# A change to a kernel

A Trainium2 kernel in raw Bass. Each change is traced through the code before it is run; then its result is given, and at the end why.

## The kernel

This version passes the check below. Parts that the changes do not touch are left out, as marked.

~~~python
from contextlib import ExitStack
import concourse.bass as bass
from concourse import mybir
F32 = mybir.dt.float32
F16 = mybir.dt.float16
BF16 = mybir.dt.bfloat16
ACT = mybir.ActivationFunctionType
ALU = mybir.AluOpType
AX = mybir.AxisListType.X
P = 128
B, N, D = 16, 256, 512
HEADS = 16
DH = D // HEADS
F = 4 * D
TT = N // P
KT = D // P
FT = F // P
HPG = P // DH
GROUPS = HEADS // HPG
QKV_W = 3 * D
EPS = 1e-6
# ... lines 22 to 27 left out
LO_Q, HI_Q, HI_K, LO_K = range(4)
V_SCALE = 16.0
WO_SCALE = 16.0
# ... lines 31 to 34 left out
Y_SCALE = V_SCALE * WO_SCALE
PIECES = [(0, 0), (0, 1), (1, 0), (1, 1)]
MSX_UNIT, MAX_TURN_UNIT = 2, 4
# ... lines 38 to 40 left out
QKV = [[("qkv", n, k) for k in range(KT)] for n in range(4)]
V = [[("v", t, k) for k in range(KT)] for t in range(TT)]
PROJ0, PROJ1 = [[("proj", t, e) for e in range(UNITS)] for t in range(TT)]
FILLER = [QKV[1][0:2], QKV[1][2:4], PROJ1[0:2], PROJ1[2:4],
          PROJ1[4:5], QKV[2][0:2], QKV[2][2:4], PROJ1[5:6],
          QKV[3][0:2], QKV[3][2:4], PROJ1[6:7], PROJ1[7:8],
          V[0][0:3], PROJ0[0:2], V[0][3:4], []]
# ... lines 48 to 55 stand in the diff
HSQ_UNIT = {2: 0, 4: 1, 6: 2}
HSQ_AT = {2: (3,), 4: (4,), 5: (5,), 8: (6,), 9: (7,)}
SUMS_BEFORE = {0: [("h", n) for n in range(1, UNITS)], 7: [("q", n) for n in range(1, 5)],
# ... lines 59 to 71 stand in the diff
def nth(b, per, k):
    return b * per + k
def tile_no(t):
    return TT - t
def live(b):
    return b is not None and not (isinstance(b, int) and b < 0)
def stages(i):
    if not isinstance(i, int):
        return i - 2, i - 1, i, i + 1, i + 2
    return tuple(b if 0 <= b < B else None for b in range(i - 2, i + 3))
def first(b):
    return isinstance(b, int) and b == 0
def filler(i, h):
# ... lines 85 to 96 stand in the diff
    if isinstance(i, int):
        return sum(len(turn_uses(j)) for j in range(-2, i))
    return (i - 1) * FULL + turn_base(1)
def turn(i, use):
    return turn_base(i) + turn_uses(i if isinstance(i, int) else 1).index(use)
def adaln_ffn_kernel(nc, x, xT, condT, w_emb, b_emb, g_norm, g_qk, w_qkv, w_out, w_fcT, w_projT, out):
    with ExitStack() as ctx:
# ... lines 104 to 111 left out
        wo_hi = sb("wo_hi", [P, KT, D], F16)
        wo_lo = sb("wo_lo", [P, KT, D], F16)
        fc_t = sb("fc_t", [P, KT, F], F16)
        proj_t = sb("proj_t", [P, FT, D], F16)
# ... lines 116 to 118 left out
        half = sb("half", [P, HEADS])
# ... lines 120 to 136 left out
        colsum = sb("colsum", [P, D])
        xT_sb = sb("xT_sb", [P, KT, N])
        xtok = sb("xtok", [P, TT, D])
        xres = sb("xres", [P, TT, D])
        junk = sb("junk", [P, D], BF16)
        ssx = sb("ssx", [P, TT])
        msx = sb("msx", [P, TT])
        rx = sb("rx", [P, TT])
# ... lines 145 to 148 left out
        rqk = sb("rqk", [P, 2, HEADS])
        qkn = sb("qkn", [P, 2, D])
# ... lines 151 to 167 left out
        xn1 = sb("xn1", [P, TT, D])
# ... lines 169 to 181 left out
        res = sb("res", [P, D])
        u = xT_sb
        emb_raw = stk[:, :, :, :].rearrange("p h a n -> p (h a n)").bitcast(F32)
        fc_raw = fc_t[:, :, :].rearrange("p k n -> p (k n)").bitcast(F32)
        hs_raw = hs[:, :, :, :].rearrange("p a u n -> p (a u n)").bitcast(F32)
        proj_raw = proj_t[:, :, :].rearrange("p k n -> p (k n)").bitcast(F32)
# ... lines 188 to 194 stand in the diff
        T = bank("T")
        FB = [bank("F0"), bank("F1")]
        YT = [T, FB[1]]
        SB = [bank("SA"), bank("SB")]
# ... lines 199 to 207 left out
        ld_xtok = sem("ld_xtok")
# ... lines 209 to 222 left out
        wq_l = sem("wq_l")
        wo_i = sem("wo_i")
        wo_h = sem("wo_h")
        s_abs = sem("s_abs")
        s_tot = sem("s_tot")
        s_gam = sem("s_gam")
# ... lines 229 to 242 left out
        ssx_r = sem("ssx_r")
# ... lines 244 to 264 left out
        msx_r = sem("msx_r")
# ... lines 266 to 270 left out
        ssq_r = sem("ssq_r")
        qkn_r = sem("qkn_r")
# ... lines 273 to 280 left out
        rx_r = sem("rx_r")
        rqk_r = sem("rqk_r")
# ... lines 283 to 285 left out
        x_t = x.rearrange("b (t p) f -> b p t f", p=P)
        out_t = out.rearrange("b (t p) f -> b p t f", p=P)
        def run(engine, iteration, qkv_weights, first_weights, last_weights):
            iteration(-2)
            qkv_weights()
            iteration(-1)
            first_weights()
            iteration(0)
            last_weights()
            iteration(1)
            iteration(2)
            with engine.Fori(3, B - 2) as i:
                iteration(i)
            iteration(B - 2)
            iteration(B - 1)
            iteration(B)
            iteration(B + 1)
        def piece_bank(b, n):
            return SB[n - 2] if first(b) and n >= 2 else QB[n % 2]
        def nothing():
# ... lines 306 to 309 left out
        def _(sp):
            for dst, src in ((cond_sb[:, :, :], condT.rearrange("(k p) b -> p k b", p=P)),
                             (bemb_sb[:, :], b_emb), (gn_sb[:, :], g_norm), (gqk_sb[:, :], g_qk)):
                sp.dma_start(dst, src).then_inc(ld_const, 16)
            for k in range(KT):
                sp.dma_start(emb_raw[:, k * 2 * D:(k + 1) * 2 * D], w_emb[k * P:(k + 1) * P, :]).then_inc(ld_emb[k], 16)
            def fc_weights(ks):
                for k in ks:
                    sp.dma_start(ffn_raw[0][k], w_fcT[k * P:(k + 1) * P, :]).then_inc(ld_fc[k], 16)
            def proj_weights(ks):
# ... lines 320 to 336 stand in the diff
                    if live(pre - 1):
                        sp.wait_ge(xlo_r, nth(pre - 1, KT, KT))
# ... lines 339 to 347 stand in the diff
                if late is not None:
                    sp.wait_ge(out_r, nth(late, TT, TT))
                    sp.dma_start(out_t[late], xres[:, :, :]).then_inc(st_out, 16)
                if ffn is not None:
                    if live(ffn - 1):
                        sp.wait_ge(st_out, nth(ffn - 1, 16, 16))
                    sp.dma_start(xres[:, :, :], x_t[ffn]).then_inc(ld_xres, 16)
                if qkv is not None:
                    sp.wait_ge(unturned, turn(i, ("piece", 3)) + 1)
                    if att is not None:
                        sp.wait_ge(s_done, nth(att, HEADS, HEADS))
                    else:
                        sp.wait_ge(emb_done, 1)
                    for j in range(HPG):
                        src, dst = slice(DH * j, DH * j + DH), slice(GROUPS * j, GROUPS * j + GROUPS)
                        for w in range(2):
                            sp.dma_start(stk[0:DH, dst, w, :], qkT[src, :, HI_Q + w, :]).then_inc(dma_stk[j], 16)
                        for c, first in ((1, LO_Q), (2, HI_Q)):
                            sp.dma_start(stk[DH * c:DH * c + DH, dst, :, :], qkT[src, :, first:first + 3:2, :]
                                         ).then_inc(dma_stk[j], 16)
            iteration(-2)
            for w in range(3):
# ... lines 370 to 376 stand in the diff
            with sp.Fori(3, B - 2) as i:
                iteration(i)
            for i in range(B - 2, B + 2):
                iteration(i)
            sp.wait_ge(st_out, nth(B - 1, 16, 16))
        @block.gpsimd
        def _(pool):
# ... lines 384 to 389 left out
            pool.memset(half[:, :], -0.5).then_inc(c_pool, 1)
            pool.memset(magic[:, :], MAGIC).then_inc(c_pool, 1)
            pool.memset(sq[:, :, :, DH:DH + 1], EPS * QKV_SCALE ** 2).then_inc(c_pool, 1)
# ... lines 393 to 398 left out
            def iteration(i):
                late, ffn, att, qkv, pre = stages(i)
                if ffn is not None:
                    for t in range(TT):
                        pool.wait_ge(var1_r, nth(ffn, TT, t + 1))
                        pool.tensor_tensor(rs1[:, t:t + 1], var1[:, t:t + 1], half[:, 0:1], ALU.pow
                                           ).then_inc(rs1_r, 1)
                def add_h(n):
# ... lines 407 to 409 left out
                    pool.tensor_tensor(acc[:, 0, :], hg[:, 0, :] if n == 1 else acc[:, 0, :], hg[:, n, :], ALU.add
                                       ).then_inc(sumh_r, 1)
                def add_q(n):
# ... lines 413 to 415 left out
                    pool.tensor_tensor(acc[:, 1, :], hq[:, 0, :] if n == 1 else acc[:, 1, :], hq[:, n, :], ALU.add
                                       ).then_inc(sumq_r, 1)
                if ffn is not None:
                    if live(ffn - 1):
# ... lines 420 to 426 left out
                for h in range(HEADS):
                    if ffn is not None and att is not None:
                        for kind, n in SUMS_BEFORE.get(h, []):
                            if kind == "h":
# ... lines 431 to 444 stand in the diff
            run(pool, iteration, nothing, first_weights, nothing)
        @block.tensor
        def _(pe):
# ... lines 448 to 450 left out
            for k in range(KT):
                pe.wait_ge(ld_emb[k], 16)
                for n in range(2):
                    mm = pe.matmul(FB[n][0:B, :], cond_sb[:, k, :], w_emb_sb[:, k, n * D:(n + 1) * D],
# ... lines 455 to 461 left out
            def weight_sums(w):
                pe.wait_ge(s_abs, 4 * (w + 1))
                pe.matmul(FB[w][:, 0:4], ones[:, :], parts[:, w, :], start=True, stop=True).then_inc(s_tot, 1)
# ... lines 465 to 470 left out
            def split_mm(dst, x_hi, x_lo, w_hi, w_lo, first, last):
                pe.matmul(dst, x_hi, w_hi, start=first, stop=False)
                pe.matmul(dst, x_hi, w_lo, start=False, stop=False)
                return pe.matmul(dst, x_lo, w_hi, start=False, stop=last)
            def qkv_mm(dst, t, n, k):
                return split_mm(dst, xn_hi[:, k, t * P:(t + 1) * P], xn_lo[:, k, t * P:(t + 1) * P],
                                wq_hi[:, k, n * D:(n + 1) * D], wq_lo[:, k, n * D:(n + 1) * D],
                                k == 0, k == KT - 1)
            def iteration(i):
                late, ffn, att, qkv, pre = stages(i)
                def open_turn(use):
                    before = turn(i, use)
                    if not (isinstance(before, int) and before == 0):
                        pe.wait_ge(unturned, before)
                def value_proj(t, k):
                    if k == 0 and first(qkv):
                        pe.wait_ge(wq_l, 3)
                    if k == 0:
                        pe.wait_ge(qkn_r, nth(qkv, 4, (1 if first(qkv) else 3) + t))
# ... lines 490 to 515 left out
                def group_max(g):
                    if g == 0:
                        pe.wait_ge(qkhi_r, nth(att, 4, 4))
                        pe.wait_ge(vlo_r, nth(att, TT, TT))
                        if live(att - 1):
                            pe.wait_ge(o_r, nth(att - 1, GROUPS, GROUPS))
                        if ffn is not None and live(ffn - 1):
                            pe.wait_ge(res_r, nth(ffn - 1, TT, 1))
                        elif ffn is not None:
                            pe.wait_ge(s_gam, 3)
# ... lines 526 to 538 left out
                def scores(h):
                    if h < GROUPS:
                        pe.wait_ge(dma_stk[h], nth(att, 16 * ROW_COPIES, 16 * ROW_COPIES))
                    if h == 0:
                        pe.wait_ge(dma_m, nth(att, 16, 16))
                        if isinstance(att, int) and att == 0:
# ... lines 545 to 553 left out
                def values(h):
# ... lines 555 to 558 left out
                    if j == 0 and (g > 0 or live(att - 1)):
# ... lines 560 to 569 left out
                def heads_turn(g):
                    pe.wait_ge(o_r, nth(att, GROUPS, g + 1))
                    open_turn(("heads", g))
# ... lines 573 to 575 left out
                def between(item):
                    kind, n, c = item
                    if kind == "qkv" and qkv is not None:
# ... lines 579 to 581 left out
                        if c == 0:
                            if first(qkv):
                                pe.wait_ge(wq_l, w + 1)
# ... lines 585 to 591 left out
                    if kind == "proj" and ffn is not None:
                        if isinstance(ffn, int) and ffn == 0:
# ... lines 594 to 598 left out
                    if kind == "v" and qkv is not None:
                        value_proj(n, c)
                if ffn is not None:
                    pe.wait_ge(unturned, turn_base(i) - 1)
                    if isinstance(ffn, int) and ffn == 0:
                        pe.wait_ge(wo_h, 2)
                    for t, k in [(0, k) for k in range(KT - 1)] + [(1, 0), (0, KT - 1)] + [(1, k) for k in range(1, KT)]:
# ... lines 606 to 611 left out
                        mm = split_mm(SB[t][:, :], oT_hi[:, k, t * P:(t + 1) * P], oT_lo[:, k, t * P:(t + 1) * P],
                                      wo_hi[:, k, :], wo_lo[:, k, :], k == 0, k == KT - 1)
# ... lines 614 to 634 left out
                for n in range(UNITS):
# ... lines 636 to 650 left out
                        group_max(3)
                    if n == MAX_TURN_UNIT and att is not None:
                        pe.wait_ge(max_r, nth(att, HEADS, HEADS))
                        open_turn(("max", 0))
# ... lines 655 to 667 stand in the diff
                        weight_sums(0)
                    for item in filler(i, h):
# ... lines 670 to 676 stand in the diff
                        for k in range(KT):
                            mm = pe.transpose(T[:, k * P:(k + 1) * P], qkn[:, n % 2, k * P:(k + 1) * P], ident[:, :])
                        mm.then_inc(turned, 1)
                    if kind == "rms" and pre is not None:
                        pe.wait_ge(rx_r, nth(pre, 1, 1))
                        open_turn(("rms", 0))
                        for t in range(TT):
                            mm = pe.matmul(T[:, t * P:(t + 1) * P], rx[:, t:t + 1].to_broadcast([P, P]),
                                           ident[:, :], start=True, stop=True)
                        mm.then_inc(turned, 1)
                    if kind == "heads" and att is not None:
                        heads_turn(n)
                    if kind == "stats" and ffn is not None:
# ... lines 690 to 696 left out
                for item in END:
                    if isinstance(item, tuple):
                        if not first(qkv):
                            between(item)
                    elif att is not None:
                        values(item)
                if att is not None:
                    heads_turn(GROUPS - 1)
# ... lines 705 to 719 stand in the diff
                act.wait_ge(s_thr, 2 * (w + 1))
                act.wait_ge(s_abs, 4 * w + 4)
                act.activation(ffn_raw[w][k], ffn_raw[w][k], ACT.Identity, bias=magic[:, 0:1],
                               scale=inv[:, w:w + 1]).then_inc(s_round, 1)
            def iteration(i):
                late, ffn, att, qkv, pre = stages(i)
                if qkv is not None:
                    act.wait_ge(cur_s_r, nth(qkv, 1, 1))
                    if live(qkv - 1):
                        act.wait_ge(vproj_done, nth(qkv - 1, TT, TT))
                    act.wait_ge(unturned, turn(i - 1, ("rms", 0)) + 1)
# ... lines 731 to 736 stand in the diff
                        act.activation(xn1[:, t, :], SB[t][:, :], ACT.Identity, bias=nb1[:, t:t + 1],
                                       scale=rs1[:, t:t + 1]).then_inc(xn1_r, 1)
                if ffn is not None:
                    for t in range(TT):
                        act.wait_ge(turned, turn(i, ("y", t)) + 1)
                        if live(ffn - 1) and t == 0:
# ... lines 743 to 745 left out
                if pre is not None:
                    act.wait_ge(ld_xtok, nth(pre, 16, 16))
                    if live(pre - 1):
                        act.wait_ge(msx_r, nth(pre - 1, 1, 1))
                    for t in range(TT):
                        if t or live(pre - 1):
                            act.wait_ge(ssx_r, nth(pre, TT, t) if t else nth(pre - 1, TT, TT))
                        act.activation(junk[:, :], xtok[:, t, :], ACT.Square, accum_out=ssx[:, t:t + 1]
                                       ).then_inc(ssx_r, 1)
                if ffn is not None:
                    act.preload_act_table(ACT.Gelu)
# ... lines 757 to 766 stand in the diff
                            act.wait_ge(hlo_r, nth(ffn - 1, UNITS, UNITS))
                            act.wait_ge(sumh_r, nth(ffn - 1, UNITS - 1, UNITS - 1))
                        act.activation(hg[:, n, :], FB[(n + 1) % 2][:, :], ACT.Gelu, scale=g_fc16[:, 0:1]
                                       ).then_inc(gelu_r, 1)
                        act.wait_ge(gelu_r, nth(ffn, UNITS, n + 1))
                        if live(ffn - 1) and n == 0:
                            act.wait_ge(proj_done, nth(ffn - 1, TT, TT))
                        act.activation(hs[:, 0, n, :], hg[:, n, :], ACT.Identity, scale=g_inv[:, 0:1]
                                       ).then_inc(hhi_r, 1)
                        if att is None:
                            square_hidden(ffn, n)
# ... lines 778 to 787 stand in the diff
                        act.activation(src, src, ACT.Exp, scale=LOGIT_SCALE).then_inc(p32_r, 1)
                        if h > BEHIND:
                            act.wait_ge(pv_done, nth(att, HEADS, h - BEHIND))
                        elif live(att - 1):
                            act.wait_ge(pv_done, nth(att - 1, HEADS, HEADS))
                        act.wait_ge(p32_r, nth(att, HEADS, h + 1))
                        act.activation(p_hi[:, h % (BEHIND + 1), :, :].rearrange("p k n -> p (k n)"), src, ACT.Copy
                                       ).then_inc(phi_r, 1)
# ... lines 796 to 802 stand in the diff
                    if qkv is not None and h in square_at(qkv):
                        n = square_at(qkv)[h]
                        act.wait_ge(qk_done, nth(qkv, 4, n + 1))
                        if n >= 2 or live(qkv - 1):
                            act.wait_ge(ssq_r, nth(qkv, 4, n - 1) if n >= 2 else nth(qkv - 1, 4, 3 + n))
                        act.activation(sq[:, n % 2, :, 0:DH],
                                       piece_bank(qkv, n)[:, :].rearrange("p (h d) -> p h d", h=HEADS),
# ... lines 810 to 816 stand in the diff
                        if n == 0 and live(qkv - 1):
                            for j in range(HPG):
                                act.wait_ge(dma_stk[j], nth(qkv - 1, 16 * ROW_COPIES, 16 * ROW_COPIES))
                        act.activation(qkT[:, :, (HI_Q, HI_K)[w], t * P:(t + 1) * P], T[:, :].rearrange("p (k n) -> p k n", k=KT),
                                       ACT.Identity, scale=g_k[:, 0:1] if w else 1.0).then_inc(qkhi_r, 1)
                    if kind == "heads" and att is not None:
# ... lines 823 to 829 left out
            def square_hidden(b, n):
                if live(b - 1) and n == 0:
                    act.wait_ge(sumq_r, nth(b - 1, UNITS - 1, UNITS - 1))
                act.activation(hq[:, n, :], hg[:, n, :], ACT.Square).then_inc(hsq_r, 1)
            def value_hi(b, t):
                act.wait_ge(vproj_done, nth(b, TT, t + 1))
                if live(b - 1):
                    act.wait_ge(pv_done, nth(b - 1, HEADS, HEADS))
                act.activation(v_hi[:, t, :, 0:DH], QB[t][:, :].rearrange("p (h d) -> p h d", h=HEADS),
                               ACT.Copy, scale=V_SCALE / QKV_SCALE).then_inc(vhi_r, 1)
            def heads_hi(i, att, g):
                act.wait_ge(turned, turn(i, ("heads", g)) + 1)
                if live(att - 1) and g == 0:
# ... lines 843 to 858 stand in the diff
                dve.tensor_scalar(mod_a[:, k, :], PV[:, k * B:(k + 1) * B], bemb_sb[:, k:k + 1],
                                  gn_sb[:, k:k + 1], ALU.add, ALU.mult).then_inc(s_mod, 1)
                dve.tensor_scalar(mod_s[:, k, :], PV[:, (KT + k) * B:(KT + k + 1) * B],
                                  bemb_sb[:, KT + k:KT + k + 1], None, ALU.add).then_inc(s_mod, 1)
            dve.wait_ge(s_mod, 2 * KT)
            def wq_low(w):
                dve.wait_ge(wq_h, w + 1)
# ... lines 866 to 872 stand in the diff
                dve.tensor_scalar(dst, ffn_raw[w][k], MAGIC, 1.0, ALU.subtract, ALU.min).then_inc(s_cut, 1)
                dve.wait_ge(s_cut, 4 * w + k + 1)
                dve.tensor_scalar(dst, dst, -1.0, None, ALU.max).then_inc(s_tern, 1)
            def magnitude(w):
                dve.wait_ge(s_tot, w + 1)
                dve.tensor_reduce(gam[:, w:w + 1], FB[w][:, 0:4], AX, ALU.add).then_inc(s_gam, 1)
                dve.wait_ge(s_gam, 2 * w + 1)
                dve.tensor_scalar(gam[:, w:w + 1], gam[:, w:w + 1], 1.0 / (D * F), None, ALU.mult
                                  ).then_inc(s_gam, 1)
                dve.wait_ge(s_gam, 2 * w + 2)
                dve.tensor_scalar(den[:, w:w + 1], gam[:, w:w + 1], EPS, None, ALU.add).then_inc(s_thr, 1)
# ... lines 884 to 886 left out
            def out_weights(step):
                if step == "add":
                    dve.wait_ge(ld_wo, 16)
                    for k in range(KT):
                        blk = wo_raw[:, k * D + k * P:k * D + (k + 1) * P]
                        dve.tensor_tensor(blk, blk, ident[:, :], ALU.add).then_inc(wo_i, 1)
                if step == "lo":
                    dve.wait_ge(wo_h, 1)
                    dve.scalar_tensor_tensor(wo_lo[:, :, :].rearrange("p k n -> p (k n)"), wo_raw, WO_SCALE,
                                             wo_hi[:, :, :].rearrange("p k n -> p (k n)"), ALU.mult, ALU.subtract
                                             ).then_inc(wo_h, 1)
            def proj_magnitude():
                magnitude(1)
                dve.tensor_scalar(g_fc16[:, :], gam[:, 0:1], 1.0 / XN_SCALE, None, ALU.mult).then_inc(s_gam, 1)
                dve.reciprocal(g_inv[:, :], gam[:, 0:1]).then_inc(s_gam, 1)
                dve.scalar_tensor_tensor(g_both[:, :], gam[:, 0:1], -1.0, gam[:, 1:2], ALU.mult, ALU.mult
                                         ).then_inc(s_gam, 1)
            def last_weights():
                dve.wait_ge(s_gam, 7)
            def input_lo(b, k):
# ... lines 907 to 909 left out
                dve.scalar_tensor_tensor(xn_lo[:, k, :], u[:, k, :], cur_s[:, k:k + 1], xn_hi[:, k, :],
                                         ALU.add, ALU.subtract).then_inc(xlo_r, 1)
            def value_lo(b, t):
                dve.wait_ge(vhi_r, nth(b, TT, t + 1))
                dve.scalar_tensor_tensor(v_lo[:, t, :, :], QB[t][:, :].rearrange("p (h d) -> p h d", h=HEADS),
                                         V_SCALE / QKV_SCALE, v_hi[:, t, :, 0:DH], ALU.mult, ALU.subtract).then_inc(vlo_r, 1)
# ... lines 916 to 923 left out
            def norm_stats(b, t):
# ... lines 925 to 930 left out
                dve.tensor_scalar(var1[:, t:t + 1], mv[:, t, 1:2], 1.0 / XN_SCALE ** 2,
                                  EPS * (Y_SCALE / XN_SCALE) ** 2, ALU.mult, ALU.add).then_inc(var1_r, 1)
            def norm_bias(b, t):
                dve.wait_ge(rs1_r, nth(b, TT, t + 1))
                dve.scalar_tensor_tensor(nb1[:, t:t + 1], mv[:, t, 0:1], -1.0, rs1[:, t:t + 1],
                                         ALU.mult, ALU.mult).then_inc(nb1_r, 1)
# ... lines 937 to 941 left out
            def heads_out(att, g):
                dve.wait_ge(pv_done, nth(att, HEADS, HPG * (g + 1)))
                pv = PV[:, 0:TT * HPG * VW].rearrange("p (t j w) -> p t j w", t=TT, j=HPG)
                if g or live(att - 1):
# ... lines 946 to 948 left out
                dve.tensor_tensor(o_sb[:, g % 2, :, :].rearrange("p t (j d) -> p t j d", j=HPG), pv[:, :, :, 0:DH],
                                  rden[:, :, :].unsqueeze(3).to_broadcast([P, TT, HPG, DH]), ALU.mult
# ... lines 951 to 954 left out
            def result(b, t):
# ... lines 956 to 958 left out
                if t == 0 or live(b - 1):
                    dve.wait_ge(out_r, nth(b, TT, 1) if t == 0 else nth(b - 1, TT, TT))
                dve.scalar_tensor_tensor(res[:, :], colsum[:, :], c1[:, t:t + 1], FB[t][:, :],
                                         ALU.mult, ALU.subtract).then_inc(res_r, 1)
            def residual(b, t):
# ... lines 964 to 966 left out
                dve.scalar_tensor_tensor(xres[:, t, :], res[:, :], c2[:, t:t + 1], xres[:, t, :],
                                         ALU.mult, ALU.add).then_inc(out_r, 1)
            def iteration(i):
                late, ffn, att, qkv, pre = stages(i)
                if qkv is not None:
                    if live(qkv - 1):
                        dve.wait_ge(xlo_r, nth(qkv - 1, KT, KT))
                    dve.tensor_scalar(cur_s[:, :], mod_s[:, :, bass.ds(qkv, 1)].rearrange("p k o -> p (k o)"),
                                      XQ_SCALE, None, ALU.mult).then_inc(cur_s_r, 1)
                if pre is not None:
                    if live(pre - 1):
                        dve.wait_ge(unturned, turn(i - 1, ("rms", 0)) + 1)
                    dve.tensor_scalar(cur_a[:, :], mod_a[:, :, bass.ds(pre, 1)].rearrange("p k o -> p (k o)"),
                                      XQ_SCALE, None, ALU.mult).then_inc(cur_a_r, 1)
# ... lines 981 to 986 left out
                    norm_stats(ffn, 0)
                maxes((2,))
                if ffn is not None:
# ... lines 990 to 995 stand in the diff
                if ffn is not None:
                    y_lo(i, ffn, 0)
                maxes((6,))
                if ffn is not None:
                    y_lo(i, ffn, 1)
                maxes((7,))
# ... lines 1002 to 1010 stand in the diff
                            input_lo(qkv, k)
                    if n == MAX_TURN_UNIT and att is not None:
                        dve.wait_ge(turned, turn(i, ("max", 0)) + 1)
                        if live(att - 1):
                            dve.wait_ge(dma_m, nth(att - 1, 16, 16))
                        dve.tensor_scalar(mrow[0:HEADS, :], T[0:HEADS, 0:N], -1.0, None, ALU.mult
                                          ).then_inc(unturned, 1)
                    if ffn is not None:
# ... lines 1019 to 1027 stand in the diff
                    if att is not None and h % HPG == BEHIND - 1 and h > HPG:
                        heads_out(att, h // HPG - 1)
                    if att is not None:
                        dve.wait_ge(phi_r, nth(att, HEADS, h + 1))
                        if h > BEHIND or live(att - 1):
                            dve.wait_ge(pv_done, nth(att, HEADS, h - BEHIND) if h > BEHIND else
                                        nth(att - 1, HEADS, HEADS))
# ... lines 1035 to 1055 stand in the diff
                        n = square_at(qkv)[h]
                        dve.wait_ge(qsq_r, nth(qkv, 4, n + 1))
                        if n >= 2 or live(qkv - 1):
                            dve.wait_ge(rqk_r, nth(qkv, 4, n - 1) if n >= 2 else nth(qkv - 1, 4, 3 + n))
                        dve.tensor_reduce(ssq[:, n % 2, :], sq[:, n % 2, :, :], AX, ALU.add).then_inc(ssq_r, 1)
                    if qkv is not None and h in norm_at(qkv):
                        n = norm_at(qkv)[h]
                        dve.wait_ge(rqk_r, nth(qkv, 4, n + 1))
                        dve.tensor_tensor(qkn[:, n % 2, :].rearrange("p (h d) -> p h d", h=HEADS),
# ... lines 1065 to 1071 stand in the diff
                        src = T[:, :].rearrange("p (k n) -> p k n", k=KT)
                        hi, lo = (qkT[:, :, s, t * P:(t + 1) * P] for s in ((HI_Q, LO_Q), (HI_K, LO_K))[w])
                        if w:
                            dve.scalar_tensor_tensor(lo, src, g_k[:, 0:1], hi, ALU.mult, ALU.subtract
                                                     ).then_inc(unturned, 1)
                        else:
                            dve.tensor_tensor(lo, src, hi, ALU.subtract).then_inc(unturned, 1)
                    if kind == "rms" and pre is not None:
                        dve.wait_ge(turned, turn(i, ("rms", 0)) + 1)
                        dve.wait_ge(cur_a_r, nth(pre, 1, 1))
                        dve.wait_ge(ld_xT, nth(pre, 16, 16))
                        for k in range(KT):
                            dve.scalar_tensor_tensor(u[:, k, :], xT_sb[:, k, :], cur_a[:, k:k + 1], T[:, 0:N],
                                                     ALU.mult, ALU.mult).then_inc(u_r if k < KT - 1 else unturned, 1)
                    if kind == "stats" and ffn is not None:
                        dve.wait_ge(turned, turn(i, ("stats", 0)) + 1)
                        if live(ffn - 1):
                            dve.wait_ge(c_r, nth(ffn - 1, 2, 2))
                        dve.tensor_scalar(st[:, :, :].rearrange("p s t -> p (s t)"), T[:, 0:2 * TT], 1.0 / F, None,
                                          ALU.mult).then_inc(unturned, 1)
                        dve.wait_ge(unturned, turn(i, ("stats", 0)) + 1)
                        dve.tensor_tensor(st2[:, :], st[:, 0, :], st[:, 0, :], ALU.mult).then_inc(st2_r, 1)
                        dve.wait_ge(st2_r, nth(ffn, 1, 1))
                        dve.scalar_tensor_tensor(var2[:, :], st[:, 1, :], EPS, st2[:, :], ALU.add, ALU.subtract
                                                 ).then_inc(var2_r, 1)
                    if h == FOLD_AT and ffn is not None:
                        dve.wait_ge(sumh_r, nth(ffn, UNITS - 1, UNITS - 1))
                        dve.wait_ge(sumq_r, nth(ffn, UNITS - 1, UNITS - 1))
                        dve.tensor_tensor(accf[:, :, :], acc[:, :, 0:N], acc[:, :, N:2 * N], ALU.add
                                          ).then_inc(fold_r, 1)
                    if h == STAT_AT and ffn is not None:
                        dve.wait_ge(rs2_r, nth(ffn, 1, 1))
                        dve.tensor_scalar(c1[:, :], st[:, 0, :], g_inv[:, 0:1], None, ALU.mult).then_inc(c_r, 1)
                        dve.tensor_scalar(c2[:, :], rs2[:, :], g_both[:, 0:1], None, ALU.mult).then_inc(c_r, 1)
# ... lines 1106 to 1117 left out
            run(dve, iteration, nothing, nothing, last_weights)
def kernel(x, cond_2048, L0_cond_W_emb, L0_cond_b_emb, L0_cond_g_norm, L0_cond_W_qkv, L0_cond_g_q, L0_cond_g_k,
# ... lines 1120 to 1141 left out
    args = [nc.dram_tensor(k, a.shape, mybir.dt.from_np(a.dtype), kind="ExternalInput").ap()
            for k, a in arrays.items()]
    out = nc.dram_tensor("out", (B, N, D), F32, kind="ExternalOutput").ap()
# ... lines 1145 to 1147 left out
~~~

## The check

Each version is built for the chip and then run in the instruction-level simulator with its race detector on. The run must end, and the outputs must be finite and agree with the reference within bounds. A version can fail by a data race, a semaphore race, a deadlock, NaN or inf, wrong values, a read of memory that it has not written, or a refusal by the build. The simulator fills memory that was never written with NaN and refuses most reads of bytes that still belong to an earlier tile. The race detector takes semaphore waits and drains, with what follows from them, as order. Queue order serves between TensorE's matmuls and transposes, except in the row-tile case below; on another engine it does not order a compute instruction's write after an earlier compute instruction's read, whatever the distance. It also counts as data races, when nothing orders them, two engines on one PSUM bank and 32-partition quadrant, reads included; two matmuls from different row tiles of one tiling mode into one bank and quadrant; and two Pool instructions in which different Q7 cores both read or both write the same 16 partitions, the cores being counted from each operand's start partition. A wait on an engine's compute instruction covers its earlier compute instructions. Most reads of SBUF or PSUM bytes last written under another tensor's name are refused, padding included.

## Change 1, to the kernel above

~~~diff
--- before.py
+++ after.py
@@ -48,8 +48,9 @@
 END = V[1][0:1] + [HEADS - 2] + V[1][1:2] + [HEADS - 1] + V[1][2:4]
 SQUARE_AT = {0: 0, 2: 1, 7: 2, 10: 3}
 NORM_AT = {3: 0, 5: 1, 9: 2, 12: 3}
-FIRST_FILLER = {0: QKV[1], 1: QKV[2], 2: QKV[3], 5: V[0][0:2], 6: V[0][2:4], 9: V[1][0:2], 10: V[1][2:4]}
-FIRST_SQUARE_AT, FIRST_NORM_AT = {0: 0, 1: 1, 4: 2, 6: 3}, {3: 0, 5: 1, 7: 2, 9: 3}
+FIRST_FILLER = {1: QKV[1], 2: QKV[2], 3: QKV[3], 5: V[0][0:2], 7: V[0][2:4], 9: V[1][0:2], 11: V[1][2:4]}
+FIRST_SQUARE_AT, FIRST_NORM_AT = {0: 0, 1: 1, 2: 2, 3: 3}, {2: 0, 4: 1, 6: 2, 9: 3}
+FIRST_TURN_AT, FIRST_RMS_AT = {0: ("rms", 0), 4: ("piece", 0), 6: ("piece", 1), 8: ("piece", 2), 10: ("piece", 3)}, 0
 TURN_AT = {4: ("piece", 0), 6: ("heads", 0), 7: ("piece", 1), 8: ("rms", 0), 10: ("heads", 1),
            11: ("piece", 2), 12: ("stats", 0), 13: ("piece", 3), 14: ("heads", 2)}
 FOLD_AT, RMS_AT, RS2_AT, STAT_AT, OUT1_AT = 11, 3, 12, 14, 15
@@ -59,13 +60,14 @@
                10: [("q", n) for n in range(5, 8)]}
 SUMS_AFTER_LOW = 3
 MAGIC = 1.5 * 2.0 ** 23
-WO_AT = {9: "add", 10: "hi", 14: "lo"}
-FC_ABS_AT, FC_SUM_AT = {0: 1, 2: 2, 5: 3}, 12
-FC_ROUND_UNIT = {0: 0, 1: 1, 2: 2, 3: 3}
-PROJ_ABS_UNIT, PROJ_ABS_AT, PROJ_SUM_AT = {4: 0, 5: 1}, {1: 2, 3: 3}, 5
-PROJ_ROUND_AT = {7: 0, 9: 1, 11: 2, 13: 3}
-FC_AT, PROJ_AT = {1: 0, 2: 1, 5: 2, 6: 3}, {8: 0, 10: 1, 12: 2, 14: 3}
-WQ_LOW_UNIT = 2
+WO_LOW_UNIT = 5
+FC_ABS_AT, FC_SUM_AT = {0: 1, 1: 2, 2: 3}, 7
+PROJ_ABS_AT, PROJ_ABS_ORDER = {7: 0, 9: 1}, (0, 1, 3, 2)
+PROJ_SUM_UNIT = 5
+PROJ_ROUND_AT = {2: 0, 4: 1, 6: 2, 9: 3}
+FC_FIRST_UNIT = 6
+FC_AT, PROJ_AT = {1: 1, 3: 2, 5: 3}, {6: 0, 8: 1, 11: 2, 13: 3}
+WQ_LOW_UNIT = {0: 0, 2: 1, 3: 2}
 COLSUM_AT = 1
 def place(h):
     return h % HPG * GROUPS + h // HPG
@@ -85,12 +87,16 @@
     return FIRST_FILLER.get(h, []) if isinstance(i, int) and i < 0 else FILLER[h]
 def square_at(b):
     return FIRST_SQUARE_AT if first(b) else SQUARE_AT
+def turn_at(i):
+    return FIRST_TURN_AT if isinstance(i, int) and i == -1 else TURN_AT
+def rms_at(i):
+    return FIRST_RMS_AT if isinstance(i, int) and i == -1 else RMS_AT
 def norm_at(b):
     return FIRST_NORM_AT if first(b) else NORM_AT
 def turn_uses(i):
     _, ffn, att, qkv, pre = stages(i)
     runs = {"y": ffn, "stats": ffn, "max": att, "heads": att, "piece": qkv, "rms": pre}
-    uses = [("y", 0), ("y", 1), ("max", 0)] + [TURN_AT[slot] for slot in sorted(TURN_AT)] + [("heads", 3)]
+    uses = [("y", 0), ("y", 1), ("max", 0)] + [turn_at(i)[slot] for slot in sorted(turn_at(i))] + [("heads", 3)]
     return [use for use in uses if runs[use[0]] is not None]
 FULL = len(turn_uses(1))
 def turn_base(i):
@@ -188,7 +194,7 @@
         hg_raw = hg[:, :, :].rearrange("p u n -> p (u n)")
         hq_raw = hq[:, :, :].rearrange("p u n -> p (u n)")
         wq_raw = [fc_raw[:, 0:F], fc_raw[:, F:2 * F], hs_raw[:, 0:F]]
-        wo_raw = hg_raw[:, F:2 * F]
+        wo_raw = fc_raw[:, 0:F]
         ffn_raw = [[proj_raw[:, 0:F], proj_raw[:, F:2 * F], hs_raw[:, F:2 * F], hg_raw[:, 0:F]],
                    [hq_raw[:, 0:F], hq_raw[:, F:2 * F], hs_raw[:, 0:F], hg_raw[:, F:2 * F]]]
         QB = [bank("QA"), bank("QB")]
@@ -320,17 +326,17 @@
                 for k in ks:
                     if k == 2:
                         sp.wait_ge(wq_l, 3)
-                    if k == 3:
-                        sp.wait_ge(wo_h, 2)
                     sp.dma_start(ffn_raw[1][k].rearrange("p (k n) -> p k n", k=KT),
                                  w_projT[k * KT * P:(k + 1) * KT * P, :].rearrange("(k p) n -> p k n", p=P)
                                  ).then_inc(ld_proj[k], 16)
+            def input_tokens(b):
+                if live(b - 1):
+                    sp.wait_ge(ssx_r, nth(b - 1, TT, TT))
+                sp.dma_start(xtok[:, :, :], x_t[b]).then_inc(ld_xtok, 16)
             def iteration(i):
                 late, ffn, att, qkv, pre = stages(i)
-                if pre is not None:
-                    if live(pre - 1):
-                        sp.wait_ge(ssx_r, nth(pre - 1, TT, TT))
-                    sp.dma_start(xtok[:, :, :], x_t[pre]).then_inc(ld_xtok, 16)
+                if pre is not None and not (isinstance(i, int) and i == 0):
+                    input_tokens(pre)
                 if isinstance(i, int) and i == -1:
                     fc_weights((0, 1))
                 if pre is not None:
@@ -339,9 +345,11 @@
                     sp.dma_start(xT_sb[:, :, :], xT[pre]).then_inc(ld_xT, 16)
                 if isinstance(i, int) and i == -1:
                     fc_weights((2, 3))
+                    sp.wait_ge(wq_l, 1)
                     sp.dma_start(wo_raw.rearrange("p (k n) -> p k n", k=KT),
                                  w_out.rearrange("(k p) n -> p k n", p=P)).then_inc(ld_wo, 16)
-                    proj_weights((0, 1, 2))
+                    proj_weights(PROJ_ABS_ORDER)
+                    input_tokens(pre + 1)
                 if att is not None:
                     sp.wait_ge(unturned, turn(i, ("max", 0)) + 1)
                     sp.dma_start(stk[MROW:MROW + 1, :, 0, :], mrow[0:HEADS, :]).then_inc(dma_m, 16)
@@ -370,7 +378,6 @@
                 sp.dma_start(wq_raw[w].rearrange("p (k n) -> p k n", k=KT),
                              w_qkv[:, w * D:(w + 1) * D].rearrange("(k p) n -> p k n", p=P)).then_inc(ld_wq[w], 16)
             iteration(-1)
-            proj_weights((3,))
             iteration(0)
             iteration(1)
             iteration(2)
@@ -431,14 +438,14 @@
                                 add_h(n)
                             else:
                                 add_q(n)
+                    if h == rms_at(i) and pre is not None:
+                        pool.wait_ge(msx_r, nth(pre, 1, 1))
+                        pool.tensor_tensor(rx[:, :], msx[:, :], half[:, 0:TT], ALU.pow).then_inc(rx_r, 1)
                     if qkv is not None and h in square_at(qkv):
                         n = square_at(qkv)[h]
                         pool.wait_ge(ssq_r, nth(qkv, 4, n + 1))
                         pool.tensor_tensor(rqk[:, n % 2, :], ssq[:, n % 2, :], half[:, :], ALU.pow
                                            ).then_inc(rqk_r, 1)
-                    if h == RMS_AT and pre is not None:
-                        pool.wait_ge(msx_r, nth(pre, 1, 1))
-                        pool.tensor_tensor(rx[:, :], msx[:, :], half[:, 0:TT], ALU.pow).then_inc(rx_r, 1)
                     if h == RS2_AT and ffn is not None:
                         pool.wait_ge(var2_r, nth(ffn, 1, 1))
                         pool.tensor_tensor(rs2[:, :], var2[:, :], half[:, 0:TT], ALU.pow).then_inc(rs2_r, 1)
@@ -655,13 +662,13 @@
                         for t in range(TT):
                             mm = pe.transpose(T[0:HEADS, t * P:(t + 1) * P], rowmax[:, t, :], ident[:, :])
                         mm.then_inc(turned, 1)
+                        if isinstance(i, int) and i == 0:
+                            weight_sums(1)
                 for item in QKV[0]:
                     between(item)
                 for h in range(HEADS):
                     if att is not None:
                         scores(h)
-                    if isinstance(i, int) and i == 0 and h == PROJ_SUM_AT:
-                        weight_sums(1)
                     if isinstance(i, int) and i == 1 and h == COLSUM_AT:
                         column_sums()
                     if isinstance(i, int) and i == -1 and h == FC_SUM_AT:
@@ -670,7 +677,7 @@
                         between(item)
                     if att is not None and h >= BEHIND:
                         values(h - BEHIND)
-                    kind, n = TURN_AT.get(h, (None, 0))
+                    kind, n = turn_at(i).get(h, (None, 0))
                     if kind == "piece" and qkv is not None:
                         pe.wait_ge(qkn_r, nth(qkv, 4, n + 1))
                         open_turn(("piece", n))
@@ -705,15 +712,16 @@
             run(pe, iteration, nothing, nothing, nothing)
         @block.scalar
         def _(act):
-            def qkv_weights():
-                for w in range(3):
+            def qkv_weights(ws):
+                for w in ws:
                     act.wait_ge(ld_wq[w], 16)
                     act.activation(wq_hi[:, :, w * D:(w + 1) * D], wq_raw[w].rearrange("p (k n) -> p k n", k=KT),
                                    ACT.Identity, scale=WQ_SCALE).then_inc(wq_h, 1)
             def magnitudes(w, k):
+                done = 4 * w + (PROJ_ABS_ORDER.index(k) if w else k)
                 act.wait_ge((ld_fc, ld_proj)[w][k], 16)
-                if w or k:
-                    act.wait_ge(s_abs, 4 * w + k)
+                if done:
+                    act.wait_ge(s_abs, done)
                 act.activation(acc[:, :, :].rearrange("p s n -> p (s n)").bitcast(BF16), ffn_raw[w][k], ACT.Abs,
                                accum_out=parts[:, w, k:k + 1]).then_inc(s_abs, 1)
             def rounded(w, k):
@@ -731,6 +739,16 @@
                     for k in range(KT):
                         act.activation(xn_hi[:, k, :], u[:, k, :], ACT.Identity, bias=cur_s[:, k:k + 1]
                                        ).then_inc(xhi_r, 1)
+                if isinstance(i, int) and i == -1:
+                    qkv_weights((2,))
+                if isinstance(i, int) and i == 0:
+                    magnitudes(1, PROJ_ABS_ORDER[2])
+                    magnitudes(1, PROJ_ABS_ORDER[3])
+                    for k in range(4):
+                        rounded(0, k)
+                    act.wait_ge(wo_i, KT)
+                    act.activation(wo_hi[:, :, :].rearrange("p k n -> p (k n)"), wo_raw, ACT.Identity,
+                                   scale=WO_SCALE).then_inc(wo_h, 1)
                 if ffn is not None:
                     for t in range(TT):
                         act.wait_ge(nb1_r, nth(ffn, TT, t + 1))
@@ -757,10 +775,6 @@
                 if isinstance(i, int) and i == -1:
                     magnitudes(0, 0)
                 for n in range(UNITS):
-                    if isinstance(i, int) and i == 0 and n in FC_ROUND_UNIT:
-                        rounded(0, FC_ROUND_UNIT[n])
-                    if isinstance(i, int) and i == 0 and n in PROJ_ABS_UNIT:
-                        magnitudes(1, PROJ_ABS_UNIT[n])
                     if ffn is not None:
                         act.wait_ge(fc_done, nth(ffn, UNITS, n + 1))
                         if live(ffn - 1) and n == 0:
@@ -778,10 +792,6 @@
                         elif n in HSQ_UNIT:
                             square_hidden(ffn, HSQ_UNIT[n])
                 for h in range(HEADS):
-                    if isinstance(i, int) and i == -1 and WO_AT.get(h) == "hi":
-                        act.wait_ge(wo_i, KT)
-                        act.activation(wo_hi[:, :, :].rearrange("p k n -> p (k n)"), wo_raw, ACT.Identity,
-                                       scale=WO_SCALE).then_inc(wo_h, 1)
                     if att is not None:
                         act.wait_ge(s_done, nth(att, HEADS, h + 1))
                         src = SB[h % 2][:, :]
@@ -796,7 +806,7 @@
                         if ffn is not None:
                             for n in HSQ_AT.get(h, ()):
                                 square_hidden(ffn, n)
-                    if isinstance(i, int) and i == 0 and h in PROJ_ABS_AT:
+                    if isinstance(i, int) and i == -1 and h in PROJ_ABS_AT:
                         magnitudes(1, PROJ_ABS_AT[h])
                     if isinstance(i, int) and i == 0 and h in PROJ_ROUND_AT:
                         rounded(1, PROJ_ROUND_AT[h])
@@ -810,7 +820,7 @@
                                        ACT.Square, scale=DH ** -0.5).then_inc(qsq_r, 1)
                     if isinstance(i, int) and i == -1 and h in FC_ABS_AT:
                         magnitudes(0, FC_ABS_AT[h])
-                    kind, n = TURN_AT.get(h, (None, 0))
+                    kind, n = turn_at(i).get(h, (None, 0))
                     if kind == "piece" and qkv is not None:
                         t, w = PIECES[n]
                         act.wait_ge(turned, turn(i, ("piece", n)) + 1)
@@ -843,16 +853,20 @@
                     act.wait_ge(y_done, nth(att - 1, TT, TT))
                 act.activation(oT_hi[:, g, :], T[:, 0:N], ACT.Copy).then_inc(ohi_r, 1)
             act.wait_ge(s_gk, 1)
-            run(act, iteration, qkv_weights, nothing, lambda: act.wait_ge(s_gam, 7))
+            run(act, iteration, lambda: qkv_weights((0, 1)), nothing, lambda: act.wait_ge(s_gam, 7))
         @block.vector
         def _(dve):
             dve.wait_ge(ld_const, 64)
             dve.wait_ge(c_pool, C_POOL)
             dve.tensor_tensor(g_k[:, :], gqk_sb[:, 0:1], gqk_sb[:, 1:2], ALU.mult).then_inc(s_gk, 1)
             dve.tensor_scalar(bemb_sb[:, 0:KT], bemb_sb[:, 0:KT], 1.0, None, ALU.add).then_inc(s_bemb, 1)
+            def mean_square(b):
+                dve.wait_ge(ssx_r, nth(b, TT, TT))
+                dve.tensor_scalar(msx[:, :], ssx[:, :], 1.0 / D, EPS, ALU.mult, ALU.add).then_inc(msx_r, 1)
             dve.wait_ge(emb_done, 1)
             for n in range(2):
                 dve.tensor_copy(xn1[0:B, n, :], FB[n][0:B, :]).then_inc(emb_copied, 1)
+            mean_square(0)
             dve.wait_ge(s_bemb, 1)
             dve.wait_ge(emb_turned, 1)
             for k in range(KT):
@@ -866,7 +880,6 @@
                 dve.scalar_tensor_tensor(wq_lo[:, :, w * D:(w + 1) * D], wq_raw[w].rearrange("p (k n) -> p k n", k=KT),
                                          WQ_SCALE, wq_hi[:, :, w * D:(w + 1) * D], ALU.mult, ALU.subtract
                                          ).then_inc(wq_l, 1)
-            wq_low(0)
             def ternary(w, k):
                 dst = fc_t[:, k, :] if w == 0 else proj_t[:, 4 * k:4 * k + 4, :].rearrange("p k n -> p (k n)")
                 dve.wait_ge(s_round, 4 * w + k + 1)
@@ -990,6 +1003,8 @@
                     norm_bias(ffn, 0)
                     norm_stats(ffn, 1)
                 maxes((3,))
+                if isinstance(i, int) and i == 0:
+                    out_weights("add")
                 if ffn is not None:
                     norm_bias(ffn, 1)
                 maxes((4, 5))
@@ -1002,9 +1017,14 @@
                 if late is not None:
                     result(late, 0)
                 for n in range(UNITS):
-                    if isinstance(i, int) and i == -1 and n == WQ_LOW_UNIT:
-                        wq_low(1)
-                        wq_low(2)
+                    if isinstance(i, int) and i == -1 and n in WQ_LOW_UNIT:
+                        wq_low(WQ_LOW_UNIT[n])
+                    if isinstance(i, int) and i == 0 and n == PROJ_SUM_UNIT:
+                        proj_magnitude()
+                    if isinstance(i, int) and i == 0 and n == WO_LOW_UNIT:
+                        out_weights("lo")
+                    if isinstance(i, int) and i == 0 and n == FC_FIRST_UNIT:
+                        ternary(0, 0)
                     maxes(MAX_BEFORE_LOW[n])
                     if n == INPUT_LOW_UNIT and qkv is not None:
                         for k in range(KT):
@@ -1019,9 +1039,8 @@
                         dve.wait_ge(hhi_r, nth(ffn, UNITS, n + 1))
                         dve.scalar_tensor_tensor(hs[:, 1, n, :], hg[:, n, :], g_inv[:, 0:1], hs[:, 0, n, :],
                                                  ALU.mult, ALU.subtract).then_inc(hlo_r, 1)
-                    if n == MSX_UNIT and pre is not None:
-                        dve.wait_ge(ssx_r, nth(pre, TT, TT))
-                        dve.tensor_scalar(msx[:, :], ssx[:, :], 1.0 / D, EPS, ALU.mult, ALU.add).then_inc(msx_r, 1)
+                    if n == MSX_UNIT and pre is not None and not first(pre):
+                        mean_square(pre)
                 if late is not None:
                     residual(late, 0)
                 for h in range(HEADS):
@@ -1035,21 +1054,17 @@
                         dve.tensor_tensor(p_lo[:, h % (BEHIND + 1), :, :],
                                           SB[h % 2][:, :].rearrange("p (k n) -> p k n", k=TT),
                                           p_hi[:, h % (BEHIND + 1), :, :], ALU.subtract).then_inc(plo_r, 1)
-                    if isinstance(i, int) and i == -1 and h in WO_AT:
-                        out_weights(WO_AT[h])
                     if isinstance(i, int) and i == -1 and h == FC_SUM_AT:
                         magnitude(0)
                     if isinstance(i, int) and i == 0 and h in FC_AT:
                         ternary(0, FC_AT[h])
-                    if isinstance(i, int) and i == 0 and h == PROJ_SUM_AT:
-                        proj_magnitude()
                     if isinstance(i, int) and i == 0 and h in PROJ_AT:
                         ternary(1, PROJ_AT[h])
                     if isinstance(i, int) and i == 1 and h == COLSUM_AT:
                         dve.wait_ge(s_cs, 1)
                         dve.tensor_copy(colsum[:, :], FB[0][:, :]).then_inc(s_cs, 1)
                         dve.wait_ge(s_cs, 2)
-                    kind, n = TURN_AT.get(h, (None, 0))
+                    kind, n = turn_at(i).get(h, (None, 0))
                     if kind == "heads" and att is not None:
                         heads_lo(att, n)
                     if qkv is not None and h in square_at(qkv):
@@ -1065,7 +1080,7 @@
                                           piece_bank(qkv, n)[:, :].rearrange("p (h d) -> p h d", h=HEADS),
                                           rqk[:, n % 2, :].unsqueeze(2).to_broadcast([P, HEADS, DH]), ALU.mult
                                           ).then_inc(qkn_r, 1)
-                    kind, n = TURN_AT.get(h, (None, 0))
+                    kind, n = turn_at(i).get(h, (None, 0))
                     if kind == "piece" and qkv is not None:
                         t, w = PIECES[n]
                         dve.wait_ge(qkhi_r, nth(qkv, 4, n + 1))
~~~

### Trace

1. The diff in order:
- `FIRST_FILLER`, `FIRST_SQUARE_AT` and `FIRST_NORM_AT` get new slots; `FIRST_TURN_AT`/`FIRST_RMS_AT` are new. These touch the QA, QB, SA, SB and T banks, `sq`, `ssq`, `rqk`, `qkn`.
- `WO_AT` goes; the FC and PROJ slots move; `WQ_LOW_UNIT` becomes a map.
- `turn_at`, `rms_at` and `turn_uses` renumber the turns of i=-1.
- `wo_raw` moves from `hg_raw[:, F:2 * F]` to `fc_raw[:, 0:F]`.
- SP: the `wo_h` wait is dropped, `input_tokens` is added, `wq_l` 1 is awaited before the w_out load, and projection loads run 0, 1, 3, 2.
- Pool: the rms pow comes before the rqk pow.
- PE: `weight_sums(1)` moves to the max turn.
- ACT: `qkv_weights((2,))`, magnitudes, roundings and the `wo_hi` copy move.
- DVE: `mean_square(0)` moves early; `wq_low`, `out_weights`, `proj_magnitude` and `ternary(0, 0)` move.

2. Turn numbering. `stages(-1)` gives qkv=0, pre=1 and the rest None. The uses become rms, piece 0 to 3 at slots 0, 4, 6, 8, 10: five, as before. PE, ACT and DVE all take `turn_at(i)`. At slot 0 the rms turn needs `rx_r` for block 1, from Pool at h=0 ahead of its rqk work; Pool needs `msx_r`, from DVE unit 2. No cycle appears there.

3. Early `mean_square(0)`. It waits for `ssx_r` 2, which ACT gives in `iteration(-2)` from the first xtok load. In `iteration(-2)` DVE skips it through `not first(pre)`, so `msx_r` is counted once for block 0. In i=-1, `mean_square(1)` follows at unit 2. This closes.

4. SP. `input_tokens(2)` in i=-1 waits for `ssx_r` 4, so the reads of block 1 are finished, and i=0 skips its own call. The w_out load overwrites `wq_raw[0]`; `wq_l` 1 follows `wq_low(0)`, which waited for `wq_h` 1, so both readers are done. Projection piece 2 keeps its `wq_l` 3 wait. Closed.

5. Magnitudes. `done` is 4, 5, 6, 7 for pieces 0, 1, 3, 2. The two calls at slots 7 and 9 and the two at the start of i=0 make `s_abs` 8, which `weight_sums(1)` awaits. `magnitude(1)` follows at DVE unit 5. PE writes FB[1] there after waiting for `max_r` 16. The counts agree.

6. First-block square and norm slots. Squares are at h = 0, 1, 2, 3, norms at 2, 4, 6, 9. DVE, at each h, runs the reduce branch (`h in square_at(qkv)`) first and the norm branch (`h in norm_at(qkv)`) after it. `ssq` and `rqk` have two slots, `n % 2`. The DVE stream for block 0 is therefore: h=0 reduce 0; h=1 reduce 1; h=2 reduce 2, then norm 0; h=3 reduce 3; h=4 norm 1; h=6 norm 2; h=9 norm 3.

7. Can the `ssq` slots be overwritten early? Reduce 2 waits for `rqk_r` nth(0, 4, 1) = 1, so Pool has finished reading slot 0. Reduce 3 waits for 2. `sq` slots: ACT's square 2 waits for `ssq_r` 1 and square 3 for 2. These hold.

8. Can the `rqk` slots be overwritten early? Pool's lines are `pool.wait_ge(ssq_r, nth(qkv, 4, n + 1))` and the pow into `rqk[:, n % 2, :]`, with no wait on `qkn_r`. For n=2 it waits for `ssq_r` 3 and writes `rqk[:, 0, :]`. The reader of piece 0's factor is norm 0, which waits only for `rqk_r` 1. Reduce 2, giving `ssq_r` 3, stands before norm 0 on DVE. So once reduce 2 ends, Pool writes slot 0 while norm 0 may be reading it. Nothing connects the two: norm 0's wait is met by Pool's first pow, and Pool's third waits on nothing after norm 0.

9. Was this ordered before? The old slots put norm 0 at h=3 and reduce 2 at h=4. `ssq_r` 3 then came from an instruction behind norm 0 on DVE, and a wait on it covered the read. Norm 1 at 5 and reduce 3 at 6 likewise. Now reduce 3 (h=3) also precedes norm 1 (h=4): Pool's n=3 write to slot 1 needs `ssq_r` 4, and norm 1 waits for `rqk_r` 2. That pair is unordered too, and norm 1 could even take piece 3's factor.

10. `qkn` slots. Norm 2 at h=6 follows DVE's handling of piece turn 0 at h=4, and norm 3 at 9 follows piece turn 1 at 6. Those hold. V work at h=5 needs `qkn_r` 1 and at h=9 needs 2, so there is no cycle.

11. `wo_raw` in `fc_t`. `fc_raw[:, 0:F]` is `fc_t` for k = 0 and 1. In i=0, unit 5, `out_weights("lo")` reads `wo_raw` on DVE and raises `wo_h` to 2. In unit 6, `ternary(0, 0)` waits for `s_round` 1 and writes `fc_t[:, 0, :]`. `s_round` 1 precedes even `wo_hi` on ACT. ffn is None here, so no hidden-unit wait intervenes, and all maxes end before the unit 4 turn. The helper bodies for inputs are partly left out, but PE needs the low weights only at i=1. No printed wait reaches the lo instruction, and queue order does not cover a DVE write after a DVE read: a second likely race, met later. The ACT read is covered, since lo waited for `wo_h` 1.

12. Weighing. The `rqk` pair in i=-1 is met first and holds on every schedule, since its missing order lies in the printed waits. Wrong numbers could follow from it, but the race detector should report the unordered Pool write and DVE read. No deadlock or build refusal emerged. The forecast is a data race on `rqk`, with the `fc_t` overwrite behind it.

Verdict before the run: it fails with a data race (chance of passing: 3 in 100).

### Result

The version failed with a data race.

~~~text
RaceCondition: Single-core race (core 0)
WRITE(rqk) without proper synchronization with prior op READ(rqk) which is DVE instruction #36, but this WRITE is only synchronized with DVE instructions through #35.
Prior Instruction I-6390 : DVE TensorTensor wait:S[rqk_r]>=1 out=[dt.float32@qkn_set:[[1024, 128], [1, 512]]] in=[dt.float32@QA_set:[[512, 128], [1, 512]], dt.float32@rqk_set:[[32, 128], [1, 16], [0, 32]]] op=AluOpType.mult  update:S[qkn_r]++1
Current Instruction I-316 :  PL TensorTensor wait:S[ssq_r]>=3 out=[dt.float32@rqk_set:[[32, 128], [1, 16]]] in=[dt.float32@ssq_set:[[32, 128], [1, 16]], dt.float32@half_set:[[16, 128], [1, 16]]] op=AluOpType.pow  update:S[rqk_r]++1
~~~

## Trying a fix

Step 8 found it: the Pool pow behind `ssq_r` 3 is ordered only through DVE #35, reduce 2, while norm 0, #36, reads `rqk`. Step 9's pair needs the same: a first-block wait on `qkn_r`. Step 11's likely race needs `wo_h` 2 before `ternary(0, 0)`.

~~~diff
--- before.py
+++ after.py
@@ -445,4 +445,6 @@
                         n = square_at(qkv)[h]
                         pool.wait_ge(ssq_r, nth(qkv, 4, n + 1))
+                        if first(qkv) and n >= 2:
+                            pool.wait_ge(qkn_r, nth(qkv, 4, n - 1))
                         pool.tensor_tensor(rqk[:, n % 2, :], ssq[:, n % 2, :], half[:, :], ALU.pow
                                            ).then_inc(rqk_r, 1)
@@ -1025,4 +1027,5 @@
                         out_weights("lo")
                     if isinstance(i, int) and i == 0 and n == FC_FIRST_UNIT:
+                        dve.wait_ge(wo_h, 2)
                         ternary(0, 0)
                     maxes(MAX_BEFORE_LOW[n])
~~~

Pool's third and fourth pows now wait for `qkn_r` 1 and 2, which norms 0 and 1 raise after needing only `rqk_r` 1 and 2, so no cycle forms. `wo_h` 2 comes from unit 5 of the same DVE stream, ahead of unit 6, and covers the low-part read. No count changes. The remaining risk is a further race or deadlock through left-out helpers around the moved weight work, hidden until now; passing is the likelier outcome. Chance of passing: 77 in 100.

The patched version passed the check.

The run confirms that the patched version passes with both waits in place; it was not run on a chip. The two `qkn_r` waits cure the `rqk` fault and keep every new slot. Pool's third and fourth first-block pows now wait for norms 0 and 1, as they did through `ssq_r` before the change. Moving reduces 2 and 3 behind those norms in `FIRST_SQUARE_AT` is another place to mend. No run tested the `wo_h` wait alone.

## Why change 1 failed

The rule that decides the case is in the check's text: a wait on an engine's compute instruction covers its earlier compute instructions, and none that stand after it. Before the change, norm 0 at slot 3 stood ahead of reduce 2 at slot 4, and norm 1 ahead of reduce 3, so Pool's wait on `ssq_r` also covered the reads of the factors.

The Trainium skill's page "Trainium Architecture — The Big Picture" calls unsynchronised access by independent engines a real hazard. A chip could therefore scale piece 0 by piece 2's factors, though no run shows how often.

The trace in hindsight. The forecast was right. Steps 6 and 8 decided it, and both hold. Step 9's second pair, norm 1 against the n=3 pow, was not reported, but the same added wait orders it in the patched version. Step 11's likely second fault, `ternary(0, 0)` overwriting `fc_t` after the `wo_raw` read, is not shown by the message. The patched version lacks it, since it adds `dve.wait_ge(wo_h, 2)` before that write. Whether the fault would have been reported without that wait is not run. Step 11 noted that helper bodies are partly left out, and its claim rests on printed waits; a left-out line could hold a wait that already covers the read, so the `wo_h` wait may not have been needed.

To carry over. When slot tables are rescheduled over a two-slot buffer whose overwrite waits on a neighbouring stage's semaphore, check that each slot's last reader still stands before the instruction that raises that semaphore on the same engine, including the emission order inside one slot; where it does not, and no other wait orders the read, the overwrite needs a wait that covers the reader.
